# A change to a kernel

A Trainium2 kernel in raw Bass. Each change is traced through the code before it is run; then its result is given, and at the end why.

## The inputs

From the reference program:

~~~python
kernel_name = 'mk_adaln_ffn_d1_seqx_r8_0ed05b'
~~~

The reference program's inputs, by name, type and shape:

~~~text
x: float32 [2, 512, 128]
cond_512: float32 [2, 64]
L0_cond_down_project: float32 [128, 32]
L0_cond_down_gamma: float32 [64, 32]
L0_cond_down_beta: float32 [64, 32]
L0_cond_up_project: float32 [32, 128]
L0_cond_up_gamma: float32 [64, 128]
L0_cond_up_beta: float32 [64, 128]
L0_ffn_gate_W: float32 [8, 128]
L0_ffn_w1_e: float32 [8, 128, 512]
L0_ffn_w3_e: float32 [8, 128, 512]
L0_ffn_w2_e: float32 [8, 512, 128]
L0_ffn_w1_s: float32 [8, 128, 64]
L0_ffn_w3_s: float32 [8, 128, 64]
L0_ffn_w2_s: float32 [8, 64, 128]
~~~

## The kernel

This version passes the check below.

~~~python
from contextlib import ExitStack
import concourse.bass as bass
from concourse import mybir
F32 = mybir.dt.float32
F32R = mybir.dt.float32r
BF16 = mybir.dt.bfloat16
I32 = mybir.dt.int32
U32 = mybir.dt.uint32
ALU = mybir.AluOpType
ACT = mybir.ActivationFunctionType
AX = mybir.AxisListType.X
P = 128
TOPK = 2
RING = 4
AHEAD = 3
RAW = 4
def build(nc, x_cols, params, w13, w2, out, B):
    D, T = x_cols.shape
    S = T // B
    TT = T // P
    TB = S // P
    E = w13.shape[1] - 1
    F = w13.shape[2] // 2
    FC = F // P
    H = 32
    C = 64
    SHARED = E
    UNITS = B * FC
    NT = TOPK * TT + E - 1
    NTP = NT + NT % 2
    PAIRS = TOPK * TT
    ALPHA = 0.5
    GATE_SHARED = ALPHA / E
    MODS = 2 * H + 2 * D
    AT_MODS, AT_COND, AT_DOWN, AT_UP = 0, MODS, MODS + B, MODS + B + H
    AT_GATE = AT_UP + D
    assert D == P and S == F == 512 and UNITS == 8 and NT == 23 and AT_GATE + E == params.shape[1]
    with ExitStack() as ctx:
        def sb(name, shape, dt=F32):
            return ctx.enter_context(nc.sbuf_tensor(name, shape, dt))
        def psum(name, shape, dt=F32):
            return ctx.enter_context(nc.psum_tensor(name, shape, dt))
        def sem(name):
            return ctx.enter_context(nc.semaphore(name))
        x2_rows = nc.dram_tensor("x2_rows", [T, 2 * D], F32R, kind="Internal").ap()
        sum_b = nc.dram_tensor("sum_b", [T + P, D], F32, kind="Internal").ap()
        sums = [out, sum_b]
        raw = sb("raw", [P, RAW, 3 * F])
        w13_hi = sb("w13_hi", [P, E + 1, 2 * F], F32R)
        w13_lo = sb("w13_lo", [P, E + 1, 2 * F], F32R)
        w2_parts = sb("w2_parts", [P, E + 1, FC, 2, D], F32R)
        pr = sb("pr", [P, params.shape[1]])
        xT = sb("xT", [P, T])
        cond_wide = sb("cond_wide", [C, B, P])
        w_down = sb("w_down", [P, B, H])
        w_up = sb("w_up", [H, B, D])
        small = sb("small", [P, T])
        inner = small[0:H]
        yT = small[:, 0:S]
        x2T = sb("x2T", [P, T])
        x2h = sb("x2h", [P, T], F32R)
        x2l = sb("x2l", [P, T], F32R)
        x2_parts = sb("x2_parts", [P, TT, 2, D], F32R)
        ident = sb("ident", [P, P])
        ident_r = sb("ident_r", [P, P], F32R)
        zeros = sb("zeros", [P, D])
        warm = sb("warm", [P, 512], BF16)
        desc = sb("desc", [P, E])
        thresholds = sb("thresholds", [P, TT])
        tile_iota = sb("tile_iota", [P, NTP])
        slot_iota = sb("slot_iota", [P, P])
        token_iota = sb("token_iota", [P, TT])
        dump_row = sb("dump_row", [P, 1])
        before = sb("before", [P, P], BF16)
        ones = sb("ones", [P, P], BF16)
        top = sb("top", [P, TOPK, TT])
        below = sb("below", [P, TOPK, TT, E])
        left = sb("left", [P, TT, E])
        cand = sb("cand", [P, TT, E])
        best = sb("best", [P, TT])
        chosen = sb("chosen", [P, TOPK, TT, E])
        sel = sb("sel", [P, TT, E], BF16)
        exps = sb("exps", [P, TT, E])
        exp_second = sb("exp_second", [P, TT])
        total = sb("total", [P, TT])
        gates = sb("gates", [P, TOPK, TT])
        filled = sb("filled", [P, E, TT])
        base = sb("base", [P, 4, 4 + E])
        place = sb("place", [P, TT, E])
        place_of = sb("place_of", [P, TOPK, TT, E])
        pos_f = sb("pos_f", [P, PAIRS])
        pos = sb("pos", [P, PAIRS], I32)
        in_tile = sb("in_tile", [P, PAIRS], I32)
        tile_at = sb("tile_at", [P, PAIRS], I32)
        hot_slot = x2_parts[:].rearrange("p j k d -> p (j k) d")
        hot_tile = sb("hot_tile", [P, PAIRS, NTP])
        payload = sb("payload", [P, PAIRS, 3], F32R)
        spread = sb("spread", [P, PAIRS, 3, NTP], F32R)
        slot_info = sb("slot_info", [P, 3, NTP])
        passed = sb("passed", [P, NTP, E])
        expert_of = sb("expert_of", [P, NTP])
        empty = sb("empty", [P, NTP])
        src_idx = sb("src_idx", [P, NTP], U32)
        dst_idx = sb("dst_idx", [P, NTP], U32)
        slot_gate = sb("slot_gate", [P, NTP])
        tile_expert = sb("tile_expert", [P, NTP], I32)
        xg = sb("xg", [P, RING, 2 * D], F32R)
        xs = sb("xs", [P, 2, 2, P], F32R)
        silu = sb("silu", [P, 2, F])
        h = sb("h", [P, 2, F])
        hh = sb("hh", [P, 2, F], F32R)
        hl = sb("hl", [P, 2, F], F32R)
        y_main = small[:, S:S + 2 * D].rearrange("p (s d) -> p s d", s=2)
        y = small[:, S + 2 * D:S + 4 * D].rearrange("p (s d) -> p s d", s=2)
        shared_rows = x2T[:].rearrange("p (j d) -> p j d", d=D)
        gu = psum("gu", [P, 4, 512])
        hT = psum("hT", [P, 2, 512])
        y_end = {NT - 2: gu[:, 2 + NT % 2], NT - 1: gu[:, NT % 2]}
        px = psum("px", [P, 512])
        py = psum("py", [P, 512])
        params_in, x_in = sem("params_in"), sem("x_in")
        w13_in = [sem(f"w13_in{r}") for r in range(RAW)]
        w2_in = [sem(f"w2_in{r}") for r in range(RAW)]
        consts, consts_step, warm_ready = sem("consts"), sem("consts_step"), sem("warm_ready")
        hi_done = sem("hi_done")
        lo_vector, lo_pool = sem("lo_vector"), sem("lo_pool")
        cond_ready, mods_done, scaled = sem("cond_ready"), sem("mods_done"), sem("scaled")
        down_ready, up_ready = sem("down_ready"), sem("up_ready")
        inner_done, relu_done, adapted = sem("inner_done"), sem("relu_done"), sem("adapted")
        x2_done, x2h_done, x2l_done = sem("x2_done"), sem("x2h_done"), sem("x2l_done")
        rows_turned, rows_done, x2_stored = sem("rows_turned"), sem("rows_done"), sem("x2_stored")
        step_done, gate_done, slot_done = sem("step_done"), sem("gate_done"), sem("slot_done")
        logits_done, below_done, second_done, exps_done = (
            sem("logits_done"), sem("below_done"), sem("second_done"), sem("exps_done"))
        sel_done, places_done, hot_done, dispatched = (
            sem("sel_done"), sem("places_done"), sem("hot_done"), sem("dispatched"))
        src_ready, dst_ready, experts_ready = sem("src_ready"), sem("dst_ready"), sem("experts_ready")
        g_done, u_done, silu_done, h_done = sem("g_done"), sem("u_done"), sem("silu_done"), sem("h_done")
        hh_done, hl_done = sem("hh_done"), sem("hl_done")
        unit_added = sem("unit_added")
        yT_copied, y_turned, shared_done = sem("yT_copied"), sem("y_turned"), sem("shared_done")
        gathered = [sem(f"gathered{r}") for r in range(RING)]
        scattered = [sem(f"scattered{s}") for s in range(2)]
        xT_done, xs_done, hT_done, y_done, y_main_done, y_out = (
            sem("xT_done"), sem("xs_done"), sem("hT_done"), sem("y_done"), sem("y_main_done"), sem("y_out"))
        sums_set, zeros_set, merged = sem("sums_set"), sem("zeros_set"), sem("merged")
        block = ctx.enter_context(nc.Block())
        def expert_at(n):
            return SHARED if n == 0 else n - 1
        def lo_count(n):
            if n in LO_ON_POOL:
                return lo_pool, 2 * (LO_ON_POOL.index(n) + 1)
            return lo_vector, 2 * sum(m not in LO_ON_POOL for m in range(n + 1))
        def w2_raw(r):
            return raw[:, r, 2 * F:3 * F].rearrange("p (c d) -> p c d", c=FC)
        def tile_loop(eng, first, last, step):
            rounds = (last - first + 1) // RING
            with eng.Fori(0, rounds) as i:
                for k in range(RING):
                    step(RING * i + (first + k), i + (first + k) // RING, (first + k) % RING)
            for t in range(first + RING * rounds, last + 1):
                step(t, t // RING, t % RING)
        @block.sync
        def _(sp):
            sp.dma_start(pr[:], params).then_inc(params_in, 16)
            sp.dma_start(xT[:], x_cols).then_inc(x_in, 16)
            for n in range(E + 1):
                e, r = expert_at(n), n % RAW
                if n >= RAW:
                    split_by, count = lo_count(n - RAW)
                    sp.wait_ge(split_by, count)
                sp.dma_start(raw[:, r, 0:2 * F], w13[:, e]).then_inc(w13_in[r], 16)
                sp.dma_start(raw[:, r, 2 * F:3 * F], w2[:, e]).then_inc(w2_in[r], 16)
                if n == 2:
                    sp.wait_ge(consts, 1)
                    sp.dma_start(out[T:T + P], zeros[:]).then_inc(zeros_set, 16)
                    sp.dma_start(sum_b.rearrange("(a p) d -> p a d", p=P),
                                 zeros[:].unsqueeze(1).to_broadcast([P, TT + 1, D])).then_inc(zeros_set, 16)
                for b in range(B if n == SUMS_AFTER else 0):
                    sp.wait_ge(shared_done, b + 1)
                    sp.dma_start(out[S * b:S * b + S].rearrange("(j p) d -> p j d", p=P),
                                 shared_rows[:, TB * b:TB * b + TB]).then_inc(sums_set, 16)
                for b in range(B if n == STORE_AFTER else 0):
                    sp.wait_ge(rows_done, b + 1)
                    sp.dma_start(x2_rows.rearrange("(j p) d -> p j d", p=P)[:, TB * b:TB * b + TB].bitcast(F32),
                                 x2_parts[:, TB * b:TB * b + TB].rearrange("p j k d -> p j (k d)").bitcast(F32)
                                 ).then_inc(x2_stored, 16)
            sp.wait_ge(sums_set, 16 * B)
            sp.wait_ge(zeros_set, 16 * 2)
            sp.wait_ge(x2_stored, 16 * B)
        @block.gpsimd
        def _(pool):
            nc.gpsimd.memset(warm[:], 0.0).then_inc(warm_ready, 1)
            nc.gpsimd.memset(ident[:], 0.0).then_inc(consts_step, 1)
            nc.gpsimd.memset(before[:], 0.0).then_inc(consts_step, 1)
            nc.gpsimd.memset(ones[:], 1.0).then_inc(consts_step, 1)
            pool.wait_ge(consts_step, 3)
            nc.gpsimd.affine_select(out=ident[:], in_=ident[:], compare_op=ALU.not_equal, fill=1.0,
                                    base=0, pattern=[[-1, P]], channel_multiplier=1).then_inc(consts_step, 1)
            nc.gpsimd.affine_select(out=before[:], in_=before[:], compare_op=ALU.is_ge, fill=1.0,
                                    base=0, pattern=[[-1, P]], channel_multiplier=1).then_inc(consts_step, 1)
            pool.wait_ge(consts_step, 5)
            nc.gpsimd.tensor_copy(ident_r[:], ident[:]).then_inc(consts_step, 1)
            for ap, pattern, start, per_partition in (
                (desc[:], [[-1, E]], E, 0),
                (thresholds[:], [[P, TT]], 0, 0),
                (tile_iota[:], [[1, NTP]], 0, 0),
                (slot_iota[:], [[1, P]], 0, 0),
                (token_iota[:], [[P, TT]], 1, 1),
                (dump_row[:], [[0, 1]], T + 1, 1),
            ):
                nc.gpsimd.iota(ap, pattern=pattern, base=start, channel_multiplier=per_partition,
                               allow_small_or_imprecise_dtypes=True).then_inc(consts_step, 1)
            nc.gpsimd.memset(zeros[:], 0.0).then_inc(consts_step, 1)
            pool.wait_ge(consts_step, 13)
            for k in range(TOPK):
                nc.gpsimd.tensor_copy(payload[:, TT * k:TT * k + TT, 0], token_iota[:]).then_inc(consts_step, 1)
            pool.wait_ge(consts_step, 15)
            nc.gpsimd.memset(thresholds[:, 0:1], -1.0).then_inc(consts, 1)
            def weights_lo(n, part):
                e, r = expert_at(n), n % RAW
                pool.wait_ge(hi_done, 2 * n + part + 1)
                if part == 0:
                    nc.gpsimd.tensor_tensor(w13_lo[:, e], raw[:, r, 0:2 * F], w13_hi[:, e].bitcast(F32),
                                            ALU.subtract).then_inc(lo_pool, 1)
                else:
                    nc.gpsimd.tensor_tensor(w2_parts[:, e, :, 1], w2_raw(r), w2_parts[:, e, :, 0].bitcast(F32),
                                            ALU.subtract).then_inc(lo_pool, 1)
            def unit_lo(u):
                pool.wait_ge(hh_done, u + 1)
                nc.gpsimd.tensor_tensor(hl[:, u % 2], h[:, u % 2], hh[:, u % 2].bitcast(F32),
                                        ALU.subtract).then_inc(hl_done, 1)
            for n in (0, 1):
                weights_lo(n, 0)
                weights_lo(n, 1)
            unit_lo(0)
            unit_lo(1)
            unit_lo(2)
            weights_lo(2, 0)
            unit_lo(3)
            def gather(t):
                if t >= RING:
                    pool.wait_ge(xT_done, t - RING + 1)
                nc.gpsimd.indirect_dma_start(
                    out=xg[:, t % RING], out_offset=None, in_=x2_rows,
                    in_offset=bass.IndirectOffsetOnAxis(ap=src_idx[:, t:t + 1], axis=0),
                ).then_inc(gathered[t % RING], 16)
            def scatter_add(t):
                pool.wait_ge(y_out, t + 1)
                if t >= 2:
                    pool.wait_ge(scattered[t % 2], 16 * (t // 2))
                nc.gpsimd.indirect_dma_start(
                    out=sums[t % 2], out_offset=bass.IndirectOffsetOnAxis(ap=dst_idx[:, t:t + 1], axis=0),
                    in_=y[:, t % 2], in_offset=None, compute_op=ALU.add,
                ).then_inc(scattered[t % 2], 16)
            pool.wait_ge(x2_stored, 16 * B)
            pool.wait_ge(src_ready, 1)
            gather(0)
            gather(1)
            weights_lo(2, 1)
            weights_lo(4, 0)
            gather(2)
            gather(3)
            weights_lo(4, 1)
            for t in range(4, RING + AHEAD - 1):
                gather(t)
            weights_lo(6, 0)
            gather(RING + AHEAD - 1)
            weights_lo(6, 1)
            pool.wait_ge(dst_ready, 1)
            pool.wait_ge(zeros_set, 16 * 2)
            pool.wait_ge(sums_set, 16 * B)
            for t in range(NT):
                if t + RING + AHEAD < NT:
                    gather(t + RING + AHEAD)
                scatter_add(t)
            pool.wait_ge(scattered[0], 16 * ((NT + 1) // 2))
            pool.wait_ge(scattered[1], 16 * (NT // 2))
            pool.dma_start(out[0:T], sum_b[0:T], accum_op=ALU.add,
                           max_dma_last_dim=8192).then_inc(merged, 16)
            pool.wait_ge(merged, 16)
        @block.scalar
        def _(act):
            def weights_hi(n, part):
                e, r = expert_at(n), n % RAW
                if part == 0:
                    act.wait_ge(w13_in[r], 16 * (n // RAW + 1))
                    nc.scalar.activation(w13_hi[:, e], raw[:, r, 0:2 * F], ACT.Copy).then_inc(hi_done, 1)
                else:
                    act.wait_ge(w2_in[r], 16 * (n // RAW + 1))
                    nc.scalar.activation(w2_parts[:, e, :, 0], w2_raw(r), ACT.Copy).then_inc(hi_done, 1)
            def silu_g(n, s):
                act.wait_ge(g_done, n + 1)
                nc.scalar.activation(silu[:, s], gu[:, s], ACT.Silu).then_inc(silu_done, 1)
            def rows_out(b):
                act.wait_ge(rows_turned, b + 1)
                nc.scalar.activation(x2_parts[:, TB * b:TB * b + TB].rearrange("p j k d -> p (j k d)"),
                                     hT[:].rearrange("p k c -> p (k c)"), ACT.Copy).then_inc(rows_done, 1)
            def unit_hi(u):
                act.wait_ge(h_done, u + 1)
                if u >= 2:
                    act.wait_ge(unit_added, u - 1)
                nc.scalar.activation(hh[:, u % 2], h[:, u % 2], ACT.Copy).then_inc(hh_done, 1)
            def shared_out(b):
                act.wait_ge(y_turned, b + 1)
                nc.scalar.activation(shared_rows[:, TB * b:TB * b + TB].rearrange("p j d -> p (j d)"), py[:],
                                     ACT.Copy).then_inc(shared_done, 1)
            weights_hi(0, 0)
            weights_hi(0, 1)
            for b in range(B):
                act.wait_ge(x2_done, b + 1)
                nc.scalar.activation(x2h[:, S * b:S * b + S], x2T[:, S * b:S * b + S], ACT.Copy).then_inc(x2h_done, 1)
            weights_hi(1, 0)
            weights_hi(1, 1)
            act.wait_ge(below_done, 1)
            nc.scalar.activation(exps[:], below[:, 0], ACT.Exp).then_inc(exps_done, 1)
            silu_g(0, 0)
            rows_out(0)
            unit_hi(0)
            silu_g(1, 1)
            rows_out(1)
            for u in range(2, UNITS):
                if u < SILU_FIRST_FROM:
                    unit_hi(u - 1)
                    silu_g(u, u % 2)
                else:
                    silu_g(u, u % 2)
                    if u == UNITS - 1:
                        weights_hi(5, 0)
                    unit_hi(u - 1)
                if u in (2, 3, 4):
                    weights_hi(u, 0)
                    weights_hi(u, 1)
            def split_x(t, s):
                act.wait_ge(xT_done, t + 1)
                nc.scalar.activation(xs[:, s].rearrange("p k q -> p (k q)"), px[:, 0:2 * P],
                                     ACT.Copy).then_inc(xs_done, 1)
            def split_h(t, s):
                act.wait_ge(hT_done, t + 1)
                nc.scalar.activation(hh[:, s], hT[:, s], ACT.Copy).then_inc(hh_done, 1)
            def y_first(t, s, acc=py):
                act.wait_ge(y_done, t + 1)
                nc.scalar.activation(y_main[:, s], acc[:, 0:D], ACT.Copy).then_inc(y_main_done, 1)
            split_x(0, 0)
            unit_hi(UNITS - 1)
            shared_out(0)
            def step(t, turn, r):
                s = r % 2
                silu_g(UNITS + t, s)
                split_x(t + 1, 1 - s)
                if not isinstance(t, int) or t >= 1:
                    split_h(t - 1, 1 - s)
                if not isinstance(t, int) or t >= 2:
                    y_first(t - 2, s)
            for t in range(LOOP_FROM):
                step(t, t // RING, t % RING)
                if t == 1:
                    shared_out(1)
                for n, part in HI_AFTER_TILE.get(t, ()):
                    weights_hi(n, part)
            tile_loop(act, LOOP_FROM, NT - 2, step)
            silu_g(UNITS + NT - 1, (NT - 1) % 2)
            split_h(NT - 2, (NT - 2) % 2)
            y_first(NT - 3, (NT - 3) % 2)
            split_h(NT - 1, (NT - 1) % 2)
            y_first(NT - 2, (NT - 2) % 2, y_end[NT - 2])
            y_first(NT - 1, (NT - 1) % 2, y_end[NT - 1])
        @block.vector
        def _(dve):
            tt, ts, stt = nc.vector.tensor_tensor, nc.vector.tensor_scalar, nc.vector.scalar_tensor_tensor
            reduce = nc.vector.tensor_reduce
            steps, gate_steps, slot_steps = [0], [0], [0]
            def gate_step(ins):
                gate_steps[0] += 1
                ins.then_inc(gate_done, 1)
            def slot_step(ins):
                slot_steps[0] += 1
                ins.then_inc(slot_done, 1)
            def step_on(ins, wait=True):
                steps[0] += 1
                ins.then_inc(step_done, 1)
                if wait:
                    dve.wait_ge(step_done, steps[0])
            def wide(a):
                return a.unsqueeze(2).to_broadcast([P, TT, E])
            def weights_lo(n, part):
                e, r = expert_at(n), n % RAW
                dve.wait_ge(hi_done, 2 * n + part + 1)
                if part == 0:
                    tt(w13_lo[:, e], raw[:, r, 0:2 * F], w13_hi[:, e].bitcast(F32), ALU.subtract).then_inc(lo_vector, 1)
                else:
                    tt(w2_parts[:, e, :, 1], w2_raw(r), w2_parts[:, e, :, 0].bitcast(F32),
                       ALU.subtract).then_inc(lo_vector, 1)
            def unit_mix(u):
                dve.wait_ge(u_done, u + 1)
                dve.wait_ge(silu_done, u + 1)
                if u >= 2:
                    dve.wait_ge(hl_done, u - 1)
                stt(h[:, u % 2], silu[:, u % 2], GATE_SHARED, gu[:, 2 + u % 2], ALU.mult, ALU.mult).then_inc(h_done, 1)
            def unit_lo(u):
                dve.wait_ge(hh_done, u + 1)
                dve.wait_ge(hl_done, u)
                tt(hl[:, u % 2], h[:, u % 2], hh[:, u % 2].bitcast(F32), ALU.subtract).then_inc(hl_done, 1)
            def yT_out(b):
                dve.wait_ge(unit_added, FC * (b + 1))
                if b:
                    dve.wait_ge(y_turned, b)
                tt(yT, hT[:, b], xT[:, S * b:S * b + S], ALU.add).then_inc(yT_copied, 1)
            dve.wait_ge(params_in, 16)
            nc.vector.tensor_copy(cond_wide[:], pr[0:C, AT_COND:AT_COND + B].unsqueeze(2).to_broadcast([C, B, P])
                                  ).then_inc(cond_ready, 1)
            dve.wait_ge(mods_done, 1)
            tt(w_down[:], gu[:, 2:4, 0:H], pr[:, AT_DOWN:AT_DOWN + H].unsqueeze(1).to_broadcast([P, B, H]),
               ALU.mult).then_inc(scaled, 1)
            step_on(nc.vector.memset(base[:], 0.0), wait=False)
            dve.wait_ge(scaled, 1)
            tt(w_down[:], w_down[:], gu[:, 2:4, H:2 * H], ALU.add).then_inc(down_ready, 1)
            dve.wait_ge(mods_done, 2)
            tt(w_up[:], gu[0:H, 0:2, 2 * H:2 * H + D], pr[0:H, AT_UP:AT_UP + D].unsqueeze(1).to_broadcast([H, B, D]),
               ALU.mult).then_inc(scaled, 1)
            dve.wait_ge(scaled, 2)
            tt(w_up[:], w_up[:], gu[0:H, 0:2, 2 * H + D:2 * H + 2 * D], ALU.add).then_inc(up_ready, 1)
            for b in range(B):
                dve.wait_ge(inner_done, b + 1)
                ts(inner[:, S * b:S * b + S], gu[0:H, 2 + b], 0.0, None, ALU.max).then_inc(relu_done, 1)
            dve.wait_ge(x_in, 16)
            for b in range(B):
                dve.wait_ge(adapted, b + 1)
                tt(x2T[:, S * b:S * b + S], hT[:, b], xT[:, S * b:S * b + S], ALU.add).then_inc(x2_done, 1)
            for b in range(B):
                dve.wait_ge(x2h_done, b + 1)
                tt(x2l[:, S * b:S * b + S], x2T[:, S * b:S * b + S], x2h[:, S * b:S * b + S].bitcast(F32),
                   ALU.subtract).then_inc(x2l_done, 1)
            dve.wait_ge(consts, 1)
            desc_w = desc[:].unsqueeze(1).to_broadcast([P, TT, E])
            def pick(k, logits, signal):
                step_on(reduce(top[:, k], logits, AX, ALU.max))
                tt(below[:, k], logits, wide(top[:, k]), ALU.subtract).then_inc(signal, 1)
                dve.wait_ge(signal, 1)
                step_on(stt(cand[:], below[:, k], 0.0, desc_w, ALU.is_equal, ALU.mult))
                step_on(reduce(best[:], cand[:], AX, ALU.max))
                step_on(tt(chosen[:, k], cand[:], wide(best[:]), ALU.is_equal))
            dve.wait_ge(logits_done, 1)
            pick(0, px[:, 0:TT * E].rearrange("p (j e) -> p j e", e=E), below_done)
            step_on(stt(left[:], chosen[:, 0], -1e30, below[:, 0], ALU.mult, ALU.add))
            pick(1, left[:], second_done)
            tt(sel[:], chosen[:, 0], chosen[:, 1], ALU.add).then_inc(sel_done, 1)
            unit_mix(0)
            dve.wait_ge(exps_done, 1)
            gate_step(reduce(total[:], exps[:], AX, ALU.add))
            gate_step(tt(left[:], exps[:], chosen[:, 1], ALU.mult))
            dve.wait_ge(places_done, 1)
            slot_step(tt(filled[:], px[:, TT * E:TT * E + E].unsqueeze(2).to_broadcast([P, E, TT]),
                         thresholds[:].unsqueeze(1).to_broadcast([P, E, TT]), ALU.is_gt))
            dve.wait_ge(gate_done, gate_steps[0])
            gate_step(nc.vector.reciprocal(total[:], total[:]))
            gate_step(reduce(exp_second[:], left[:], AX, ALU.add))
            dve.wait_ge(slot_done, slot_steps[0])
            slot_step(reduce(base[:, 0, 4:], filled[:], AX, ALU.add))
            dve.wait_ge(gate_done, gate_steps[0])
            gate_step(ts(gates[:, 0], total[:], 1.0 - ALPHA, None, ALU.mult))
            dve.wait_ge(slot_done, slot_steps[0])
            slot_step(tt(base[:, 1, 4:], base[:, 0, 4:], base[:, 0, 3:3 + E], ALU.add))
            gate_step(stt(gates[:, 1], total[:], 1.0 - ALPHA, exp_second[:], ALU.mult, ALU.mult))
            dve.wait_ge(slot_done, slot_steps[0])
            slot_step(tt(base[:, 2, 4:], base[:, 1, 4:], base[:, 1, 2:2 + E], ALU.add))
            dve.wait_ge(gate_done, gate_steps[0])
            flat_gates = gates[:].rearrange("p k j -> p (k j)")
            gate_step(nc.vector.tensor_copy(payload[:, :, 1], flat_gates))
            dve.wait_ge(slot_done, slot_steps[0])
            slot_step(tt(base[:, 3, 4:], base[:, 2, 4:], base[:, 2, 0:E], ALU.add))
            dve.wait_ge(gate_done, gate_steps[0])
            gate_step(tt(payload[:, :, 2], flat_gates, payload[:, :, 1].bitcast(F32), ALU.subtract))
            dve.wait_ge(slot_done, slot_steps[0])
            slot_step(stt(place[:], base[:, 3, 3:3 + E].unsqueeze(1).to_broadcast([P, TT, E]), float(P),
                          px[:, 0:TT * E].rearrange("p (j e) -> p j e", e=E), ALU.mult, ALU.add))
            unit_mix(1)
            dve.wait_ge(slot_done, slot_steps[0])
            slot_step(tt(place_of[:], chosen[:], place[:].unsqueeze(1).to_broadcast([P, TOPK, TT, E]), ALU.mult))
            dve.wait_ge(slot_done, slot_steps[0])
            slot_step(reduce(pos_f[:], place_of[:].rearrange("p k j e -> p (k j) e"), AX, ALU.add))
            dve.wait_ge(slot_done, slot_steps[0])
            slot_step(nc.vector.tensor_copy(pos[:], pos_f[:]))
            dve.wait_ge(slot_done, slot_steps[0])
            slot_step(ts(tile_at[:], pos[:], P.bit_length() - 1, None, ALU.logical_shift_right))
            slot_step(ts(in_tile[:], pos[:], P - 1, None, ALU.bitwise_and))
            dve.wait_ge(slot_done, slot_steps[0])
            slot_step(tt(hot_tile[:], tile_at[:].unsqueeze(2).to_broadcast([P, PAIRS, NTP]),
                         tile_iota[:].unsqueeze(1).to_broadcast([P, PAIRS, NTP]), ALU.is_equal))
            unit_mix(2)
            dve.wait_ge(gate_done, gate_steps[0])
            dve.wait_ge(slot_done, slot_steps[0])
            slot_step(tt(spread[:], hot_tile[:].unsqueeze(2).to_broadcast([P, PAIRS, 3, NTP]),
                         payload[:].bitcast(F32).unsqueeze(3).to_broadcast([P, PAIRS, 3, NTP]), ALU.mult))
            dve.wait_ge(x2_stored, 16 * B)
            for k in range(TOPK):
                tt(hot_slot[:, TT * k:TT * k + TT], in_tile[:, TT * k:TT * k + TT].unsqueeze(2).to_broadcast([P, TT, P]),
                   slot_iota[:].unsqueeze(1).to_broadcast([P, TT, P]), ALU.is_equal).then_inc(hot_done, 1)
                if k == 0:
                    unit_mix(3)
            step_on(tt(passed[:], tile_iota[:].unsqueeze(2).to_broadcast([P, NTP, E]),
                       base[:, 3, 4:].unsqueeze(1).to_broadcast([P, NTP, E]), ALU.is_ge))
            step_on(reduce(expert_of[:], passed[:], AX, ALU.add))
            ts(tile_expert[:], expert_of[:], float(E - 1), None, ALU.min).then_inc(experts_ready, 1)
            unit_mix(4)
            dve.wait_ge(dispatched, 1)
            step_on(nc.vector.tensor_copy(slot_info[:], px[:, 0:3 * NTP].rearrange("p (c t) -> p c t", c=3)))
            ts(src_idx[:], slot_info[:, 0], -1.0, 0.0, ALU.add, ALU.max).then_inc(src_ready, 1)
            step_on(tt(slot_gate[:], slot_info[:, 1], slot_info[:, 2], ALU.add), wait=False)
            step_on(ts(empty[:], slot_info[:, 0], 0.0, dump_row[:, 0:1], ALU.is_equal, ALU.mult))
            stt(dst_idx[:], slot_info[:, 0], -1.0, empty[:], ALU.add, ALU.add).then_inc(dst_ready, 1)
            for u in range(5, UNITS):
                unit_mix(u)
                unit_lo(u - 1)
                if u == YT_AFTER:
                    yT_out(0)
            unit_lo(UNITS - 1)
            def mix(t, s):
                dve.wait_ge(u_done, UNITS + t + 1)
                dve.wait_ge(silu_done, UNITS + t + 1)
                stt(h[:, s], silu[:, s], slot_gate[:, bass.ds(t, 1)], gu[:, 2 + s], ALU.mult,
                    ALU.mult).then_inc(h_done, 1)
            def split_h(t, s):
                dve.wait_ge(hh_done, UNITS + t + 1)
                tt(hl[:, s], hT[:, s], hh[:, s].bitcast(F32), ALU.subtract).then_inc(hl_done, 1)
            def y_rows(t, s, sent, acc=py):
                dve.wait_ge(y_main_done, t + 1)
                if sent is not None:
                    dve.wait_ge(scattered[s], 16 * sent)
                tt(y[:, s], y_main[:, s], acc[:, D:2 * D], ALU.add).then_inc(y_out, 1)
            def step(t, turn, r):
                s = r % 2
                mix(t, s)
                if not isinstance(t, int) or t >= 1:
                    split_h(t - 1, 1 - s)
                if not isinstance(t, int) or t >= 4:
                    y_rows(t - 2, s, RING // 2 * turn + r // 2 - 1)
                elif t >= 2:
                    y_rows(t - 2, s, None)
            for t in range(LOOP_FROM):
                step(t, t // RING, t % RING)
                for n, part in LO_AFTER_TILE.get(t, ()):
                    weights_lo(n, part)
                if t == 0:
                    yT_out(1)
            tile_loop(dve, LOOP_FROM, NT - 1, step)
            split_h(NT - 1, (NT - 1) % 2)
            y_rows(NT - 2, (NT - 2) % 2, (NT - 2) // 2, y_end[NT - 2])
            y_rows(NT - 1, (NT - 1) % 2, (NT - 1) // 2, y_end[NT - 1])
        @block.tensor
        def _(pe):
            mm = nc.tensor.matmul
            def busy(count):
                for _ in range(count):
                    mm(py[:], warm[:, 0:P], warm[:], start=True, stop=True)
            pe.wait_ge(warm_ready, 1)
            busy(WARM)
            pe.wait_ge(cond_ready, 1)
            for bank, part in ((2, slice(0, 2 * H)), (0, slice(2 * H, MODS))):
                for b in range(B):
                    i = mm(gu[:, bank + b, part], cond_wide[:, b], pr[0:C, part], start=True, stop=True)
                i.then_inc(mods_done, 1)
                busy(WARM_MODS)
            pe.wait_ge(x_in, 16)
            pe.wait_ge(down_ready, 1)
            for b in range(B):
                mm(gu[0:H, 2 + b], w_down[:, b], xT[:, S * b:S * b + S], start=True, stop=True).then_inc(inner_done, 1)
            pe.wait_ge(up_ready, 1)
            for b in range(B):
                pe.wait_ge(relu_done, b + 1)
                mm(hT[:, b], w_up[:, b], inner[:, S * b:S * b + S], start=True, stop=True).then_inc(adapted, 1)
            for j in range(TT):
                if j % TB == 0:
                    busy(WARM_LOGITS)
                pe.wait_ge(x2_done, j // TB + 1)
                i = mm(px[:, E * j:E * j + E], x2T[:, P * j:P * j + P], pr[:, AT_GATE:AT_GATE + E],
                       start=True, stop=True)
            i.then_inc(logits_done, 1)
            def unit1(u):
                b, c, s = u // FC, u % FC, u % 2
                pe.wait_ge(x2l_done, b + 1)
                if u >= 2:
                    pe.wait_ge(h_done, u - 1)
                tokens = slice(S * b, S * b + S)
                for part, done in ((0, g_done), (1, u_done)):
                    cols = slice(F * part + P * c, F * part + P * c + P)
                    acc = gu[:, 2 * part + s]
                    mm(acc, w13_hi[:, SHARED, cols], x2h[:, tokens], start=True, stop=False)
                    mm(acc, w13_hi[:, SHARED, cols], x2l[:, tokens], start=False, stop=False)
                    mm(acc, w13_lo[:, SHARED, cols], x2h[:, tokens], start=False, stop=True).then_inc(done, 1)
            def unit2(u):
                b, c, s = u // FC, u % FC, u % 2
                pe.wait_ge(hl_done, u + 1)
                hi, lo = w2_parts[:, SHARED, c, 0], w2_parts[:, SHARED, c, 1]
                mm(hT[:, b], hi, hh[:, s], start=(c == 0), stop=False)
                mm(hT[:, b], lo, hh[:, s], start=False, stop=False)
                mm(hT[:, b], hi, hl[:, s], start=False, stop=(c == FC - 1)).then_inc(unit_added, 1)
            def turn_y(b):
                pe.wait_ge(yT_copied, b + 1)
                if b:
                    pe.wait_ge(shared_done, b)
                for j in range(TB):
                    i = nc.tensor.transpose(py[:, P * j:P * j + P], yT[:, P * j:P * j + P], ident[:])
                i.then_inc(y_turned, 1)
            def turn_rows(b):
                pe.wait_ge(x2l_done, b + 1)
                if b:
                    pe.wait_ge(rows_done, b)
                for j in range(TB):
                    for k, part in enumerate((x2h, x2l)):
                        i = nc.tensor.transpose(
                            hT[:, j // 2, 256 * (j % 2) + P * k:256 * (j % 2) + P * k + P].bitcast(F32R),
                            part[:, S * b + P * j:S * b + P * j + P], ident_r[:])
                i.then_inc(rows_turned, 1)
            pe.wait_ge(consts, 1)
            split_by, count = lo_count(0)
            pe.wait_ge(split_by, count)
            turn_rows(0)
            unit1(0)
            pe.wait_ge(sel_done, 1)
            places = px[:, 0:TT * E].rearrange("p (j e) -> p j e", e=E)
            mm(places, before[:], sel[:], start=True, stop=False)
            for by in range(1, TT):
                mm(places[:, by:], ones[:], sel[:, 0:TT - by], start=False, stop=(by == TT - 1))
            for j in range(TT):
                i = mm(px[:, TT * E:TT * E + E], ones[:], sel[:, j], start=(j == 0), stop=(j == TT - 1))
            i.then_inc(places_done, 1)
            turn_rows(1)
            unit1(1)
            unit1(2)
            pe.wait_ge(rows_done, B)
            unit2(0)
            unit1(3)
            unit2(1)
            unit1(4)
            unit2(2)
            for n in range(PAIRS):
                pe.wait_ge(hot_done, n // TT + 1)
                i = mm(px[:, 0:3 * NTP], hot_slot[:, n], spread[:, n].rearrange("p c t -> p (c t)"),
                       start=(n == 0), stop=(n == PAIRS - 1))
                if n == TT - 1:
                    unit1(5)
            i.then_inc(dispatched, 1)
            unit2(3)
            unit1(6)
            unit1(7)
            unit2(4)
            def transpose_x(t, turn, r):
                pe.wait_ge(gathered[r], 16 * (turn + 1))
                for k in range(2):
                    i = nc.tensor.transpose(px[:, P * k:P * k + P].bitcast(F32R), xg[:, r, P * k:P * k + P], ident_r[:])
                i.then_inc(xT_done, 1)
            expert = [pe.alloc_register(f"expert{r}") for r in range(RING)]
            def load_expert(t, r):
                pe.reg_load(expert[r], tile_expert[0:1, bass.ds(t, 1)])
            def layer1(t, r, load=True):
                e, s = pe.snap(expert[r], min_val=0, max_val=E), r % 2
                pe.wait_ge(xs_done, t + 1)
                for part, done in ((0, g_done), (1, u_done)):
                    if part and load:
                        load_expert(t + 1, (r + 1) % RING)
                    acc = gu[:, 2 * part + s]
                    cols = slice(part * F, part * F + F)
                    mm(acc, xs[:, s, 0], w13_hi[:, bass.ds(e, 1), cols], start=True, stop=False)
                    mm(acc, xs[:, s, 0], w13_lo[:, bass.ds(e, 1), cols], start=False, stop=False)
                    mm(acc, xs[:, s, 1], w13_hi[:, bass.ds(e, 1), cols], start=False, stop=True).then_inc(done, 1)
            def transpose_h(t, s):
                pe.wait_ge(h_done, UNITS + t + 1)
                for c in range(FC):
                    i = nc.tensor.transpose(hT[:, s, P * c:P * c + P], h[:, s, P * c:P * c + P], ident[:])
                i.then_inc(hT_done, 1)
            def layer2(t, r, first=False, acc=py):
                e, s = pe.snap(expert[r], min_val=0, max_val=E), r % 2
                pe.wait_ge(hl_done, UNITS + t + 1)
                if first:
                    pe.wait_ge(shared_done, B)
                elif acc is py:
                    pe.wait_ge(y_out, t)
                for c in range(FC):
                    f = slice(P * c, P * c + P)
                    mm(acc[:, 0:2 * D], hh[:, s, f],
                       w2_parts[:, bass.ds(e, 1), c].rearrange("p e k d -> p (e k d)"), start=(c == 0), stop=False)
                    i = mm(acc[:, 0:D], hl[:, s, f],
                           w2_parts[:, bass.ds(e, 1), c, 0].rearrange("p e d -> p (e d)"),
                           start=False, stop=(c == FC - 1))
                i.then_inc(y_done, 1)
            def step(t, turn, r):
                layer1(t, r)
                if not isinstance(t, int) or t >= 1:
                    transpose_x(t + 1, turn + (r + 1) // RING, (r + 1) % RING)
                    transpose_h(t - 1, (r + 1) % 2)
                if not isinstance(t, int) or t >= 2:
                    layer2(t - 2, (r + 2) % RING, first=isinstance(t, int) and t == 2)
            pe.wait_ge(src_ready, 1)
            transpose_x(0, 0, 0)
            unit2(5)
            turn_y(0)
            pe.wait_ge(experts_ready, 1)
            load_expert(0, 0)
            pe.wait_ge(h_done, UNITS - 1)
            for t in range(LOOP_FROM):
                split_by, count = lo_count(t)
                pe.wait_ge(split_by, count)
                split_by, count = lo_count(t + 1)
                pe.wait_ge(split_by, count - 1)
                step(t, t // RING, t % RING)
                if t == 0:
                    transpose_x(1, 0, 1)
                    unit2(UNITS - 2)
                    unit2(UNITS - 1)
                    pe.wait_ge(h_done, UNITS)
                if t == 1:
                    turn_y(1)
            split_by, count = lo_count(E)
            pe.wait_ge(split_by, count)
            tile_loop(pe, LOOP_FROM, NT - 2, step)
            layer1(NT - 1, (NT - 1) % RING, load=False)
            transpose_h(NT - 2, (NT - 2) % 2)
            layer2(NT - 3, (NT - 3) % RING)
            transpose_h(NT - 1, (NT - 1) % 2)
            layer2(NT - 2, (NT - 2) % RING, acc=y_end[NT - 2])
            layer2(NT - 1, (NT - 1) % RING, acc=y_end[NT - 1])
WARM, WARM_MODS, WARM_LOGITS = 9, 1, 1
STORE_AFTER, SUMS_AFTER = 4, 7
YT_AFTER = 6
SILU_FIRST_FROM = 6
LOOP_FROM = 8
LO_ON_POOL = (0, 1, 2, 4, 6)
HI_AFTER_TILE = {0: ((5, 1), (6, 0)), 1: ((6, 1),), 2: ((7, 0),), 3: ((7, 1),), 4: ((8, 0),), 5: ((8, 1),)}
LO_AFTER_TILE = {0: ((3, 0), (3, 1)), 1: ((5, 0),), 2: ((5, 1),), 3: ((7, 0),), 4: ((7, 1),), 5: ((8, 0),), 6: ((8, 1),)}
def kernel(**inputs):
    import numpy as np
    import concourse.bacc as bacc
    from concourse.bass_utils import run_bass_kernel_spmd
    given = {k: np.asarray(v) for k, v in inputs.items()}
    x = given["x"]
    B, S, D = x.shape
    E, _, F = given["L0_ffn_w1_e"].shape
    w1_s, w3_s, w2_s = (given["L0_ffn_" + n] for n in ("w1_s", "w3_s", "w2_s"))
    w1 = np.concatenate([given["L0_ffn_w1_e"].transpose(1, 0, 2), w1_s.transpose(1, 0, 2).reshape(D, 1, F)], axis=1)
    w3 = np.concatenate([given["L0_ffn_w3_e"].transpose(1, 0, 2), w3_s.transpose(1, 0, 2).reshape(D, 1, F)], axis=1)
    w2 = np.concatenate([given["L0_ffn_w2_e"], w2_s.reshape(1, F, D)], axis=0)
    small = [np.concatenate([given["L0_cond_" + n] for n in ("down_gamma", "down_beta", "up_gamma", "up_beta")], axis=1),
             given["cond_512"].T, given["L0_cond_down_project"], given["L0_cond_up_project"], given["L0_ffn_gate_W"].T]
    params = np.concatenate([np.pad(a, ((0, 128 - a.shape[0]), (0, 0))) for a in small], axis=1)
    laid = {
        "x_cols": x.reshape(B * S, D).T,
        "params": params,
        "w13": np.concatenate([w1, w3], axis=2),
        "w2": w2.reshape(E + 1, F // 128, 128, D).transpose(2, 0, 1, 3).reshape(128, E + 1, F // 128 * D),
    }
    nc = bacc.Bacc("TRN2", target_bir_lowering=False, num_devices=1)
    arrays, args = {}, []
    for name, a in laid.items():
        a = np.ascontiguousarray(a)
        arrays["in_" + name] = a
        args.append(nc.dram_tensor("in_" + name, a.shape, mybir.dt.from_np(a.dtype), kind="ExternalInput").ap())
    args.append(nc.dram_tensor("out_0", (B * S + 128, D), F32, kind="ExternalOutput").ap())
    build(nc, *args, B)
    result = run_bass_kernel_spmd(nc, [arrays], core_ids=[0]).results[0]["out_0"]
    return result[:B * S].reshape(B, S, D)
~~~

## The check

Each version is built for the chip and then run in the instruction-level simulator with its race detector on. The run must end, and the outputs must be finite and agree with the reference within bounds. A version can fail by a data race, a semaphore race, a deadlock, NaN or inf, wrong values, a read of memory that it has not written, or a refusal by the build. The simulator fills memory that was never written with NaN and refuses most reads of bytes that still belong to an earlier tile.

## Change 1, to the kernel above

~~~diff
--- before.py
+++ after.py
@@ -144,6 +144,7 @@
         xT_done, xs_done, hT_done, y_done, y_main_done, y_out = (
             sem("xT_done"), sem("xs_done"), sem("hT_done"), sem("y_done"), sem("y_main_done"), sem("y_out"))
         sums_set, zeros_set, merged = sem("sums_set"), sem("zeros_set"), sem("merged")
+        HALVES = (slice(0, F // 2), slice(F // 2, F))
         block = ctx.enter_context(nc.Block())
         def expert_at(n):
             return SHARED if n == 0 else n - 1
@@ -335,9 +336,9 @@
                 act.wait_ge(xT_done, t + 1)
                 nc.scalar.activation(xs[:, s].rearrange("p k q -> p (k q)"), px[:, 0:2 * P],
                                      ACT.Copy).then_inc(xs_done, 1)
-            def split_h(t, s):
+            def split_h(t, s, cols=slice(0, F)):
                 act.wait_ge(hT_done, t + 1)
-                nc.scalar.activation(hh[:, s], hT[:, s], ACT.Copy).then_inc(hh_done, 1)
+                nc.scalar.activation(hh[:, s, cols], hT[:, s, cols], ACT.Copy).then_inc(hh_done, 1)
             def y_first(t, s, acc=py):
                 act.wait_ge(y_done, t + 1)
                 nc.scalar.activation(y_main[:, s], acc[:, 0:D], ACT.Copy).then_inc(y_main_done, 1)
@@ -362,7 +363,8 @@
             silu_g(UNITS + NT - 1, (NT - 1) % 2)
             split_h(NT - 2, (NT - 2) % 2)
             y_first(NT - 3, (NT - 3) % 2)
-            split_h(NT - 1, (NT - 1) % 2)
+            for cols in HALVES:
+                split_h(NT - 1, (NT - 1) % 2, cols)
             y_first(NT - 2, (NT - 2) % 2, y_end[NT - 2])
             y_first(NT - 1, (NT - 1) % 2, y_end[NT - 1])
         @block.vector
@@ -520,9 +522,9 @@
                 dve.wait_ge(silu_done, UNITS + t + 1)
                 stt(h[:, s], silu[:, s], slot_gate[:, bass.ds(t, 1)], gu[:, 2 + s], ALU.mult,
                     ALU.mult).then_inc(h_done, 1)
-            def split_h(t, s):
-                dve.wait_ge(hh_done, UNITS + t + 1)
-                tt(hl[:, s], hT[:, s], hh[:, s].bitcast(F32), ALU.subtract).then_inc(hl_done, 1)
+            def split_h(t, s, half=0, cols=slice(0, F)):
+                dve.wait_ge(hh_done, UNITS + t + 1 + half)
+                tt(hl[:, s, cols], hT[:, s, cols], hh[:, s, cols].bitcast(F32), ALU.subtract).then_inc(hl_done, 1)
             def y_rows(t, s, sent, acc=py):
                 dve.wait_ge(y_main_done, t + 1)
                 if sent is not None:
@@ -544,7 +546,8 @@
                 if t == 0:
                     yT_out(1)
             tile_loop(dve, LOOP_FROM, NT - 1, step)
-            split_h(NT - 1, (NT - 1) % 2)
+            for half, cols in enumerate(HALVES):
+                split_h(NT - 1, (NT - 1) % 2, half, cols)
             y_rows(NT - 2, (NT - 2) % 2, (NT - 2) // 2, y_end[NT - 2])
             y_rows(NT - 1, (NT - 1) % 2, (NT - 1) // 2, y_end[NT - 1])
         @block.tensor
@@ -669,7 +672,7 @@
                 for c in range(FC):
                     i = nc.tensor.transpose(hT[:, s, P * c:P * c + P], h[:, s, P * c:P * c + P], ident[:])
                 i.then_inc(hT_done, 1)
-            def layer2(t, r, first=False, acc=py):
+            def layer2(t, r, first=False, acc=py, halves=False):
                 e, s = pe.snap(expert[r], min_val=0, max_val=E), r % 2
                 pe.wait_ge(hl_done, UNITS + t + 1)
                 if first:
@@ -677,6 +680,8 @@
                 elif acc is py:
                     pe.wait_ge(y_out, t)
                 for c in range(FC):
+                    if halves and c == FC // 2:
+                        pe.wait_ge(hl_done, UNITS + t + 2)
                     f = slice(P * c, P * c + P)
                     mm(acc[:, 0:2 * D], hh[:, s, f],
                        w2_parts[:, bass.ds(e, 1), c].rearrange("p e k d -> p (e k d)"), start=(c == 0), stop=False)
@@ -719,7 +724,7 @@
             layer2(NT - 3, (NT - 3) % RING)
             transpose_h(NT - 1, (NT - 1) % 2)
             layer2(NT - 2, (NT - 2) % RING, acc=y_end[NT - 2])
-            layer2(NT - 1, (NT - 1) % RING, acc=y_end[NT - 1])
+            layer2(NT - 1, (NT - 1) % RING, acc=y_end[NT - 1], halves=True)
 WARM, WARM_MODS, WARM_LOGITS = 9, 1, 1
 STORE_AFTER, SUMS_AFTER = 4, 7
 YT_AFTER = 6
~~~

### Trace

1. The hunks in order.
 - `HALVES = (slice(0, F // 2), slice(F // 2, F))` is a Python constant, columns 0:256 and 256:512.
 - ScalarE `split_h` gains `cols`; it touches `hh[:, s, cols]`, PSUM `hT[:, s, cols]` and `hh_done`.
 - The ScalarE tail calls `split_h(NT - 1, ...)` twice, once per half.
 - VectorE `split_h` gains `half` and `cols`; its wait is `hh_done` at `UNITS + t + 1 + half`, and it touches `hl`, `hT`, `hh` and `hl_done`.
 - The VectorE tail calls it twice.
 - TensorE `layer2` gains `halves`, with an extra `hl_done` wait at `c == FC // 2`.
 - The last `layer2` call passes `halves=True`.

2. Do the names resolve before use? `F` = 512 is set at the head of `build`, and `HALVES` is defined before `nc.Block()`, so all engine closures see it. The default `cols=slice(0, F)` gives 0:512, the same elements as before, so calls with t below 22 are unaltered. `half=0` keeps their old wait value. `FC` = 4, so `FC // 2` = 2.

3. `hh_done` counts. The units give 8 increments, and tiles 0 to 21 give one each, for 30. Tile 22 now gives 31 and 32, both from ScalarE in queue order, each attached to its activation.
 VectorE `split_h(22)` waits for 8 + 22 + 1 + 0 = 31, then 32. A middle trip, t = 10, waits for 19, as before. The Pool waits on `hh_done` stop at unit 3. Value 31 can be met only once the first half is complete, because ScalarE is strict FIFO and there is one incrementing engine. The count is right.

4. `hl_done` counts. The units give 8 (Pool 0 to 3, then VectorE 4 to 7, the latter held by `dve.wait_ge(hl_done, u)`). Tiles 0 to 21 bring it to 30, and the last tile gives 31 and 32.
 `layer2(22)` waits for 8 + 22 + 1 = 31 at entry and 8 + 22 + 2 = 32 at c = 2. `layer2(21)` waits for 30, which tile 21 gives. No wait expects a value that is never reached, so no deadlock arises here. No increment comes from two unordered engines this late.

5. TensorE data in `layer2(22)`, s = 0. For c = 0 and 1, f covers columns 0:256. `hh` and `hl` for those columns are written by the first halves. `hl_done` at 31 follows VectorE's first half, which itself followed `hh_done` at 31, so both operands are ready. For c = 2 and 3, columns 256:512, the wait at 32 covers both in the same way.
 While TensorE reads `hh[:, 0, 0:256]`, ScalarE may write `hh[:, 0, 256:512]`: this is SBUF and the bytes are disjoint. The accumulator is `y_end[22]` = `gu[:, 0]`; its flag order is unchanged, with start only at c = 0 on 256 columns. The last reader of `gu[:, 0]` is `silu_g(30)`, which precedes `h_done` 31, hence `transpose_h(22)`. That part closes.

6. Could ScalarE overwrite `hh[:, 0]` while tile 20 still reads it? `split_h(22)` on ScalarE waits for `hT_done` 23, and `transpose_h(22)` is issued after `layer2(20)` on TensorE. Matmuls complete in program order, so `layer2(20)` has finished. VectorE's writes to `hl[:, 0]` come later still.

7. PSUM bank of `hT`. `hT = psum("hT", [P, 2, 512])` in fp32: each s takes 512 × 4 = 2048 bytes, exactly one bank. Columns 0:256 and 256:512 of `hT[:, 0]` are therefore two halves of the same bank, over all 128 partitions.
 Which accesses can overlap in that bank? ScalarE's queue:
 - half 0: wait `hT_done` 23, read `hT[:, 0, 0:256]`, increment `hh_done` to 31;
 - half 1: wait `hT_done` 23, already met, read `hT[:, 0, 256:512]`, increment to 32.

 VectorE's queue:
 - half 0: wait `hh_done` 31, read `hT[:, 0, 0:256]`, increment `hl_done` to 31;
 - half 1: wait `hh_done` 32, read `hT[:, 0, 256:512]`.

8. Does anything order ScalarE's half 1 against VectorE's half 0? ScalarE's half 1 waits on nothing from VectorE: its only wait is `act.wait_ge(hT_done, t + 1)`. VectorE's half 0 asks only for 31, which is ScalarE's half 0. Both become ready at the same event, the end of ScalarE's first half, so they start together on bank `hT[:, 0]`.
 Before the change, the single wait for 31 placed VectorE's only read after ScalarE's only read of the bank. The split removes that order.

9. Is read against read harmless? By the Trainium skill's page "PSUM — Partial Sum Buffer", two engines on one bank × quadrant collide, ScalarE read with VectorE read included and at disjoint columns; the chip does not arbitrate, raises `PSUM_COLLISION`, and the readers mostly get wrong data. Different columns do not help, and both operands span all four quadrants. This is an unordered PSUM bank conflict, on every schedule the semaphores allow.

10. Remaining places. Do other ScalarE and VectorE pairs share a bank in the tail? `y_first(21)` reads `gu[:, 3]` and `y_rows(21)` waits for `y_main_done` 22. `y_first(22)` reads `gu[:, 0]`, and `y_rows(22)` waits for 23. Both are ordered. VectorE's second half follows ScalarE's by `hh_done` 32, and no later ScalarE access touches `hT`. TensorE writes `hT` no more after `transpose_h(22)`. Half-width operands are fp32 at byte offset 1024, aligned and legal; the float32r output goes to SBUF as before.

11. Weighing. Counts, operands and SBUF order all hold; byte for byte the computed values would be right. The one fault is the concurrent read of bank `hT[:, 0]` by ScalarE (columns 256:512) and VectorE (columns 0:256). It is certain to be unordered. The doubt is only whether the detector reports two reads at disjoint columns; since bank conflicts count as races in the check, the forecast is a data race.

Verdict before the run: it fails with a data race (chance of passing: 24 in 100).

### Result

The version failed with a data race.

~~~text
PsumBankConflict: PSUM bank conflict (core 0): DVE READ(hT) and the earlier Activation READ(hT) both use PSUM bank 4, partitions 0-31, and nothing orders them: the earlier instruction is Activation instruction #132 and engine DVE is only synchronized with Activation instructions through #131.
Prior Instruction I-594 : ACT Activation wait:S[hT_done]>=23 out=[dt.float32r@hh_set+256:[[1024, 128], [1, 256]]] in=[dt.float32@hT_set+256:[[1024, 128], [1, 256]], 0, 1, 0] func=ActivationFunctionType.Copy  update:S[hh_done]++1
Current Instruction I-934 : DVE TensorTensor wait:S[hh_done]>=31 out=[dt.float32r@hl_set:[[1024, 128], [1, 256]]] in=[dt.float32@hT_set:[[1024, 128], [1, 256]], dt.float32@hh_set:[[1024, 128], [1, 256]]] op=AluOpType.subtract  update:S[hl_done]++1
~~~

## Trying a fix

Step 8 found it: I-594 is ScalarE's second half (#132, `hT_set+256`), while I-934, VectorE's first half, waits only for `hh_done` 31, hence #131. Bank 4 is shared. Moving half two into idle `px` separates the banks and keeps the overlap that a wait would remove.

~~~diff
--- before.py
+++ after.py
@@ -145,5 +145,5 @@
             sem("xT_done"), sem("xs_done"), sem("hT_done"), sem("y_done"), sem("y_main_done"), sem("y_out"))
         sums_set, zeros_set, merged = sem("sums_set"), sem("zeros_set"), sem("merged")
-        HALVES = (slice(0, F // 2), slice(F // 2, F))
+        HALVES = ((slice(0, F // 2), hT[:, (NT - 1) % 2]), (slice(F // 2, F), px[:]))
         block = ctx.enter_context(nc.Block())
         def expert_at(n):
@@ -337,7 +337,8 @@
                 nc.scalar.activation(xs[:, s].rearrange("p k q -> p (k q)"), px[:, 0:2 * P],
                                      ACT.Copy).then_inc(xs_done, 1)
-            def split_h(t, s, cols=slice(0, F)):
+            def split_h(t, s, cols=slice(0, F), acc=None):
+                acc = hT[:, s] if acc is None else acc
                 act.wait_ge(hT_done, t + 1)
-                nc.scalar.activation(hh[:, s, cols], hT[:, s, cols], ACT.Copy).then_inc(hh_done, 1)
+                nc.scalar.activation(hh[:, s, cols], acc[:, cols], ACT.Copy).then_inc(hh_done, 1)
             def y_first(t, s, acc=py):
                 act.wait_ge(y_done, t + 1)
@@ -364,6 +365,6 @@
             split_h(NT - 2, (NT - 2) % 2)
             y_first(NT - 3, (NT - 3) % 2)
-            for cols in HALVES:
-                split_h(NT - 1, (NT - 1) % 2, cols)
+            for cols, acc in HALVES:
+                split_h(NT - 1, (NT - 1) % 2, cols, acc)
             y_first(NT - 2, (NT - 2) % 2, y_end[NT - 2])
             y_first(NT - 1, (NT - 1) % 2, y_end[NT - 1])
@@ -523,7 +524,8 @@
                 stt(h[:, s], silu[:, s], slot_gate[:, bass.ds(t, 1)], gu[:, 2 + s], ALU.mult,
                     ALU.mult).then_inc(h_done, 1)
-            def split_h(t, s, half=0, cols=slice(0, F)):
+            def split_h(t, s, half=0, cols=slice(0, F), acc=None):
+                acc = hT[:, s] if acc is None else acc
                 dve.wait_ge(hh_done, UNITS + t + 1 + half)
-                tt(hl[:, s, cols], hT[:, s, cols], hh[:, s, cols].bitcast(F32), ALU.subtract).then_inc(hl_done, 1)
+                tt(hl[:, s, cols], acc[:, cols], hh[:, s, cols].bitcast(F32), ALU.subtract).then_inc(hl_done, 1)
             def y_rows(t, s, sent, acc=py):
                 dve.wait_ge(y_main_done, t + 1)
@@ -547,6 +549,6 @@
                     yT_out(1)
             tile_loop(dve, LOOP_FROM, NT - 1, step)
-            for half, cols in enumerate(HALVES):
-                split_h(NT - 1, (NT - 1) % 2, half, cols)
+            for half, (cols, acc) in enumerate(HALVES):
+                split_h(NT - 1, (NT - 1) % 2, half, cols, acc)
             y_rows(NT - 2, (NT - 2) % 2, (NT - 2) // 2, y_end[NT - 2])
             y_rows(NT - 1, (NT - 1) % 2, (NT - 1) // 2, y_end[NT - 1])
@@ -668,8 +670,9 @@
                     mm(acc, xs[:, s, 0], w13_lo[:, bass.ds(e, 1), cols], start=False, stop=False)
                     mm(acc, xs[:, s, 1], w13_hi[:, bass.ds(e, 1), cols], start=False, stop=True).then_inc(done, 1)
-            def transpose_h(t, s):
+            def transpose_h(t, s, halves=False):
                 pe.wait_ge(h_done, UNITS + t + 1)
                 for c in range(FC):
-                    i = nc.tensor.transpose(hT[:, s, P * c:P * c + P], h[:, s, P * c:P * c + P], ident[:])
+                    acc = HALVES[2 * c // FC][1] if halves else hT[:, s]
+                    i = nc.tensor.transpose(acc[:, P * c:P * c + P], h[:, s, P * c:P * c + P], ident[:])
                 i.then_inc(hT_done, 1)
             def layer2(t, r, first=False, acc=py, halves=False):
@@ -723,5 +726,5 @@
             transpose_h(NT - 2, (NT - 2) % 2)
             layer2(NT - 3, (NT - 3) % RING)
-            transpose_h(NT - 1, (NT - 1) % 2)
+            transpose_h(NT - 1, (NT - 1) % 2, halves=True)
             layer2(NT - 2, (NT - 2) % RING, acc=y_end[NT - 2])
             layer2(NT - 1, (NT - 1) % RING, acc=y_end[NT - 1], halves=True)
~~~

ScalarE's second half now reads `px` while VectorE's first reads `hT[:, 0]`; VectorE reaches `px` only at `hh_done` 32. The new risk is reuse of `px`: its last reader, `split_x(22)`, raises `xs_done` to 23, for which `layer1(22)` waits before `transpose_h(22)`. Counts, allocated banks and column numbers stay the same, and the final `hT_done` covers both banks. A hidden second fault looks unlikely. Chance of passing: 92 in 100.

The patched version passed the check.

The run confirms that separating the two reads by bank removes the fault, and it showed no second one; the patched version was not run on a chip. The patch cures the conflict without a further wait: the half-width splits stay, ScalarE's second read may still overlap VectorE's first, and nothing of the change is taken back. Its cost is another use of `px` at the end.

## Why change 1 failed

The Trainium skill's page "PSUM — Partial Sum Buffer" gives the rule: reads by ScalarE and VectorE of one bank × quadrant at the same time collide even at disjoint columns, with `PSUM_COLLISION` and mostly wrong data. By that page, the collision would occur on a chip whenever the two reads overlap; this version was not run on one.

The trace in hindsight. Step 8 decided it: nothing from VectorE holds back ScalarE's second half. Step 9 supplied the rule on two reads.

Step 5 is false at "`y_end[22]` = `gu[:, 0]`": `NT - 1: gu[:, NT % 2]` with NT = 23 gives `gu[:, 1]`. Its last earlier reader is therefore `silu_g(29)`, not `silu_g(30)`; that read precedes `h_done` 30, so the step's conclusion survives.

Step 10 is false at "`y_first(22)` reads `gu[:, 0]`": it reads `gu[:, 1]`. The ordering by `y_main_done` 23 holds.

The counts recomputed (31 and 32 for both `hh_done` and `hl_done`) stand, in the patched version too. The failing result settles step 11's doubt: the checker reports two reads at disjoint columns. Step 11 is too wide at "byte for byte the computed values would be right": that holds only without the collision, in which, as step 9 says, the readers mostly get wrong data.

To carry over. When a PSUM read by one engine is split into pieces that another engine follows piece by piece, check whether the pieces share a bank × quadrant: a signal after the first piece no longer orders the first engine's second read against the other engine's first, and disjoint columns do not help.
